# A change to a kernel

A Trainium2 kernel in raw Bass. Each change is traced through the code before it is run; then its result is given, and at the end why.

## The inputs

From the reference program:

~~~python
kernel_name = 'mk_flamingo_gated_d2_seqx_r4_040c79'
~~~

The reference program's inputs, by name, type and shape:

~~~text
x: float32 [2, 1024, 256]
ctx_768: float32 [2, 154, 192]
g_xattn: float32 [2]
g_ffn: float32 [2]
L0_xattn_Wq: float32 [256, 1024]
L0_xattn_Wk: float32 [192, 1024]
L0_xattn_Wv: float32 [192, 1024]
L0_xattn_Wo: float32 [1024, 256]
L0_xattn_bo: float32 [256]
L0_ffn_W1: float32 [8, 256, 1024]
L0_ffn_b1: float32 [8, 1024]
L0_ffn_W2: float32 [8, 512, 256]
L0_ffn_b2: float32 [8, 256]
L0_ffn_Wr: float32 [256, 8]
L0_ffn_br: float32 [8]
L1_xattn_Wq: float32 [256, 1024]
L1_xattn_Wk: float32 [192, 1024]
L1_xattn_Wv: float32 [192, 1024]
L1_xattn_Wout: float32 [1024, 256]
L1_xattn_bout: float32 [256]
L1_ffn_cn_w1: float32 [256, 256]
L1_ffn_cn_b1: float32 [256]
L1_ffn_cn_w2: float32 [256, 128]
L1_ffn_cn_b2: float32 [128]
L1_ffn_cn_w3: float32 [128, 64]
L1_ffn_cn_b3: float32 [64]
L1_ffn_cn_w4: float32 [64, 1]
L1_ffn_cn_b4: float32 [1]
L1_ffn_gc_w1: float32 [256, 128]
L1_ffn_gc_b1: float32 [128]
L1_ffn_gc_w2: float32 [128, 64]
L1_ffn_gc_b2: float32 [64]
L1_ffn_gc_w3: float32 [64, 1]
L1_ffn_gc_b3: float32 [1]
L1_ffn_adaptive_range: float32 [1]
~~~

## The kernel

This version passes the check below. Parts that the changes do not touch are left out, as marked.

~~~python
from contextlib import ExitStack
import numpy as np
import concourse.bass as bass
from concourse import mybir
F32 = mybir.dt.float32
F32R = mybir.dt.float32r
U32 = mybir.dt.uint32
ALU = mybir.AluOpType
ACT = mybir.ActivationFunctionType
AX = mybir.AxisListType
P = 128
EPS = 1e-5
# ... lines 13 to 25 left out
def flamingo(nc, t_in, out):
    B, S, D = t_in["x"].shape
    T = B * S
    NT = T // P
    DK = D // P
# ... lines 31 to 34 left out
    NC = INNER // P
    E, _, H2 = t_in["L0_ffn_W1"].shape
    H = H2 // 2
# ... lines 38 to 43 left out
    STEPS = 4 * NT
# ... lines 45 to 51 left out
    with ExitStack() as ctx:
        def sb(name, shape, dt=F32):
            return ctx.enter_context(nc.sbuf_tensor(name, shape, dt))
        sems = {}
        def sem(name):
            if name not in sems:
                sems[name] = ctx.enter_context(nc.semaphore(name))
            return sems[name]
        banks = ctx.enter_context(nc.psum_tensor("banks", [P, 8, 512], F32))
# ... lines 61 to 78 left out
        before = sb("before", [P, P])
        def split_parts(offset, **shapes):
            with ExitStack() as place:
                if offset:
                    place.enter_context(nc.sbuf_tensor("before_" + "_".join(shapes), [P, offset], F32))
                return [place.enter_context(nc.sbuf_tensor(n, shape, F32R)) for n, shape in shapes.items()]
# ... lines 85 to 135 left out
        reg_a.at = Q_AT + 2 * NC * PAIR + 10 * PAIR
# ... lines 137 to 140 left out
        reg_a.at = Q_AT
# ... lines 142 to 144 left out
        reg_a.at = 0
# ... lines 146 to 148 left out
        reg_a.at = Q_AT + NB * DK * BLK
# ... lines 150 to 162 left out
        reg_b.at = 0
        xn_all = reg_b.part(NT * D, "p (t d) -> p t d", t=NT)
        reg_b.at = 0
# ... lines 166 to 172 left out
        reg_b.at = 6 * INNER + NC * D - 2 * H
        xeT = reg_b.buffer[:, reg_b.at - 4 * H:reg_b.at - 4 * H + 4 * D].rearrange("p (r k n) -> p r k n", r=4, k=DK)
        F16 = mybir.dt.float16
        reg_b.at = NT * D
# ... lines 177 to 179 left out
        reg_b.at = 6 * INNER + NC * D
# ... lines 181 to 186 left out
        reg_b.at = 8704 - E * 2 * HK
        b1 = reg_b.part(E * 2 * HK, "p (e m) -> p e m", e=E)
        at = [0]
# ... lines 190 to 220 left out
        Wr = sb("Wr", [P, DK, E])
        br = sb("br", [P, E])
        logits = sb("logits", [P, NT, E])
# ... lines 224 to 250 left out
        y_slots = nc.dram_tensor("y_slots", [SLOTS * P, D], F32, kind="Internal").ap()
        row_of = slot_part[:, 0].rearrange("p c t -> p (c t)")
        start_of = slot_part[:, 1].rearrange("p c t -> p (c t)")
        negmax = sb("negmax", [P, 2, 4])
        sums = sb("sums", [P, 2, 4])
        recip = sb("recip", [P, 2, 4])
        scores = banks[:, 0:4, :].rearrange("p (r u) n -> p r u n", r=2)
        probsT_ps = banks[:, 4:6, :].rearrange("p u n -> p (u n)")
        o_ps = banks[:, 6, :]
        misc_ps = banks[:, 7, :]
        block = ctx.enter_context(nc.Block())
        def finals(eng, *names_counts):
            for name, count in names_counts:
                eng.wait_ge(sem(name), count)
        def load_keys_values(eng, layer):
            for w, dst, name in (("Wk", (Wk, Wk1)[layer], "wk_in0"), ("Wv", (Wv, Wv1)[layer], "wv_in0")):
                src = t_in[f"L{layer}_xattn_{w}"].rearrange("(k p) n -> p k n", p=CK)
                eng.dma_start(dst, src).then_inc(sem("kv_in1" if layer else name), 16)
        def load_attention(eng, layer):
            n = f"L{layer}_xattn_"
            eng.dma_start((Wq, Wq1)[layer], t_in[n + "Wq"].rearrange("(k p) n -> p k n", p=P)).then_inc(sem("qo_in1" if layer else "wq_in0"), 16)
            wo = ("Wo", "Wout")[layer]
            eng.dma_start((Wo, Wo1)[layer], t_in[n + wo].rearrange("(c p) n -> p c n", p=P)).then_inc(sem("qo_in1" if layer else "wo_in0"), 16)
        def load_bias(eng, layer):
            bo = ("bo", "bout")[layer]
            eng.dma_start(gated_bo[:], t_in[f"L{layer}_xattn_{bo}"].partition_broadcast(P)).then_inc(sem("bo_in"), 16)
        def kv_units():
            units = [("k", c, 0) for c in range(NC)]
            units += [("v", b, half) for b in range(2) for half in range(2)]
            units += [("r", b, half) for b in range(2) for half in range(2)]
            return units
        KV0 = len(kv_units())
        def kv_bank(n):
            return banks[:, n % 4] if n < NC else banks[:, 4 + (n - NC) % 3]
        def pe_kv(pe, kinds):
            pe.wait_ge(sem("wk_in0"), 16)
            for n, (kind, a, half) in enumerate(kv_units()):
                if kind not in kinds:
                    continue
                if n == NC:
                    pe.wait_ge(sem("wv_in0"), 16)
                    pe.wait_ge(sem("rem_ready"), 2)
                if n >= (4 if n < NC else NC + 3):
                    pe.wait_ge(sem("kv_sb"), n - (3 if n < NC else 2))
                bank = kv_bank(n)
                for k in range(2):
                    if kind == "k":
                        o, l, r = bank[:, 0:KEYS], Wk[:, k, a * P:(a + 1) * P], ctxT[:, k, :]
                    else:
                        r = Wv[:, k, half * 512:(half + 1) * 512]
                        start = a * NKEY
                        l = ctxT[:, k, start:start + P] if kind == "v" else ctx_rem[:, k, a, :]
                        o = bank
                    mm = pe.matmul(o, l, r, start=(k == 0), stop=(k == 1))
                mm.then_inc(sem("kv_ps"), 1)
        def dve_kv(dve, L, kinds):
            for n, (kind, a, half) in enumerate(kv_units()):
                if kind not in kinds:
                    continue
                dve.wait_ge(sem("kv_ps"), n + 1)
                bank = kv_bank(n)
                if kind == "k":
                    for i in range(2):
                        rows = slice(64 * i, 64 * i + 64)
                        last = dve.tensor_scalar_mul(K0[rows, :, a, i * NKEY:(i + 1) * NKEY],
                                                     bank[rows, 0:KEYS].rearrange("p (b n) -> p b n", b=2), L.scale)
                elif kind == "v":
                    for i in range(2):
                        last = dve.tensor_copy(
                            V[:, a, half * 4:half * 4 + 4, i, i * 64:(i + 1) * 64],
                            bank.rearrange("p (c i n) -> p c i n", c=4, i=2)[:, :, i, :])
                else:
                    for j in range(L.hs):
                        rows = slice(L.rw * j, L.rw * (j + 1))
                        blk = (2 * j) // L.hs
                        col = (j * L.dh) % P
                        for g in range(2):
                            last = dve.tensor_copy(
                                V[rows, a, half * 4 + 2 * g + blk, 2, col:col + L.dh],
                                bank[rows, (g * L.hs + j) * L.dh:(g * L.hs + j + 1) * L.dh])
# ... lines 331 to 338 stand in the diff
                if n == 0:
                    pe.wait_ge(sem("kv_in1"), 32)
                if kind == "k" and a == 0:
                    pe.wait_ge(sem("ctx_shifted"), 1)
                if KV1_FREE[n]:
                    pe.wait_ge(sem("kv1_raw"), KV1_FREE[n])
                keys = slice(a % 2 * 2 * P, a % 2 * 2 * P + KEYS)
                bank = banks[:, KV1_BANKS[n]]
                for k in range(2):
                    if kind == "k":
                        mm = pe.matmul(bank[:, 0:KEYS], Wk1[:, k, a * P:(a + 1) * P], ctx_shifted[:, k, keys],
                                       start=(k == 0), stop=(k == 1))
                    else:
                        left = ctxT[:, k, a * P:(a + 1) * P] if kind == "v" else ctx_rem1[:, k, :]
                        mm = pe.matmul(bank, left, Wv1[:, k, half * 512:(half + 1) * 512], start=(k == 0), stop=(k == 1))
                mm.then_inc(sem("kv1_ps"), 1)
        def act_kv1(act, units):
            for n in units:
                kind, a, half = KV1_UNITS[n]
                act.wait_ge(sem("kv1_ps"), n + 1)
                bank = banks[:, KV1_BANKS[n]]
                if kind == "k":
                    last = act.activation(K1[:, a, :], bank[:, 0:KEYS], ACT.Copy, scale=L1.scale)
                elif kind == "v":
                    last = act.copy(V1[:, half * 4:half * 4 + 4, a, :], bank.rearrange("p (c n) -> p c n", c=4))
                else:
                    act.wait_ge(sem("v_zero"), 1)
                    for j in range(2):
                        rows = slice(64 * j, 64 * j + 64)
                        last = act.copy(V1[rows, half * 4 + j:half * 4 + 4:2, 2, :],
                                        bank[rows, :].rearrange("p (g j n) -> p g j n", g=2, j=2)[:, :, j, :])
                last.then_inc(sem("kv1_raw"), 1)
        def bodies(eng, L, emit):
            for first, end, peeled, before, batch, after in L.bodies:
                if peeled:
                    emit(first, first == 0, end == NT // 2, before, batch, after)
                else:
                    with eng.Fori(first, end) as i:
                        emit(i, False, False, before, batch, after)
        def pair_bodies(eng, L, emit):
            for first, end, peeled in L.bodies:
                if peeled:
                    emit(first, first == 0, end == PAIRS)
                else:
                    with eng.Fori(first, end) as i:
                        emit(i, False, False)
        def pe_split(pe, o, left, right, start, stop):
            pe.matmul(o, left[0], right[0], start=start, stop=False)
            pe.matmul(o, left[0], right[1], start=False, stop=False)
            return pe.matmul(o, left[1], right[0], start=False, stop=stop)
        def pe_scores(pe, s, g, r, b):
            for u in range(2):
                c, o = 2 * g + u, scores[:, g % 2, u, 0:KEYS]
                mm = pe.matmul(o, q[:, r, c, :], K0[:, b, c, :], start=True, stop=True)
            mm.then_inc(sem("s_ps"), 1)
        def pe_transpose_x(pe, src):
            for k in range(DK):
                mm = pe.transpose(misc_ps[:, k * P:(k + 1) * P], src[:, k * P:(k + 1) * P], ident[:])
            mm.then_inc(sem("xt_ps"), 1)
        def pe_q(pe, r, half):
            for c in range(4):
                for k in range(DK):
                    mm = pe.matmul(misc_ps[:, c * P:(c + 1) * P], Wq[:, k, (4 * half + c) * P:(4 * half + c + 1) * P],
                                   xT[:, r, k, :], start=(k == 0), stop=(k == DK - 1))
            mm.then_inc(sem("q_ps"), 1)
        def pe_probsT(pe, g):
            for m in range(5):
                mm = pe.transpose(probsT_ps[:, m * P:(m + 1) * P], normed[:, g % 2, m * P:(m + 1) * P], ident[:])
            mm.then_inc(sem("pt_ps"), 1)
        def pe_pv(pe, g, b):
            for u in range(2):
                for i in range(3):
                    m = 2 * u + i if i < 2 else 4
                    mm = pe.matmul(o_ps[:, u * P:(u + 1) * P], V[:, b, 2 * g + u, i, :],
                                   probsT[:, g % 2, m * P:(m + 1) * P], start=(i == 0), stop=(i == 2))
            mm.then_inc(sem("o_ps"), 1)
        def pe_out(pe, r):
            for c in range(NC):
                mm = pe_split(pe, misc_ps[:, 0:D], (oT0_high[:, r, c, :], oT0_low[:, r, c, :]),
                              (Wo0_high[:, c, :], Wo0_low[:, c, :]), c == 0, c == NC - 1)
# ... lines 419 to 535 left out
        def pe_pairs(pe):
            t0, s0 = NT, STEPS
            pe.wait_ge(sem("xn_ready"), t0 + 2)
# ... lines 539 to 545 left out
            def emit(i, first, last):
# ... lines 547 to 594 left out
                if not first:
                    pe.wait_ge(sem("y_done"), t0 + 2 * i - 1)
# ... lines 597 to 603 left out
                if not last:
                    if first:
                        pe.wait_ge(sem("q2_sb"), 4)
                    else:
                        pe.wait_ge(sem("y_done"), t0 + 2 * i)
                    pe.wait_ge(sem("xn_ready"), t0 + 2 * i + 4)
# ... lines 610 to 633 left out
            pe.wait_ge(sem("y_done"), t0 + NT - 2)
# ... lines 635 to 755 left out
        def add_y(dve, L, t, r, y):
            t0 = NT * L.index
            dve.wait_ge(sem("y_ps"), t0 + t + 1)
            dve.wait_ge(sem("xb_ready"), t0 + t + 1)
            dve.scalar_tensor_tensor(tile_of(x, t), y, gates[:, L.index:L.index + 1],
                                     x_biased[:, r, :], ALU.mult, ALU.add).then_inc(sem("y_done"), 1)
        def last_stats(dve, L):
            t0 = NT * L.index
            for t in (NT - 2, NT - 1):
                dve.wait_ge(sem("y_done"), t0 + t + 1)
                stats_of(dve, t, "out")
            for t in (NT - 2, NT - 1):
                aggregate(dve, t, "out", t0 + t + 1, t == NT - 1)
        def dve_pairs(dve):
            t0, s0 = NT, STEPS
# ... lines 771 to 814 left out
            def emit(i, first, last):
                for n in range(8):
# ... lines 817 to 822 left out
                    if n in (5, 7) and not first:
                        dve.wait_ge(sem("y_done"), t0 + 2 * i + n // 2 - 3)
                    if n == 6 and not first:
                        dve.wait_ge(sem("stats_out"), t0 + 2 * i - 1)
                    if n == 0 and not (first or is_body(i, 1)):
                        dve.wait_ge(sem("stats_out"), t0 + 2 * i - 2)
# ... lines 829 to 865 left out
            dve.wait_ge(sem("stats_out"), t0 + NT - 2)
# ... lines 867 to 998 left out
        def x_and_bias(pool, t0, t, r, y_done):
            pool.wait_ge(sem("xn_ready"), t0 + t + 1)
# ... lines 1001 to 1010 left out
                    t = 2 * i + r
                    for g in range(4):
                        s = 4 * t + g
                        pool.wait_ge(sem("recip_ready"), s + 1)
                        if not (first and r == 0 and g < 2):
                            pool.wait_ge(sem("pt_ps"), s - 1)
                        pr = probs[:, g % 2, :].rearrange("p (j n) -> p j n", j=L.hs)
                        whole = normed[:, g % 2, 0:512].rearrange("p (j n) -> p j n", j=L.hs)
                        rest = normed[:, g % 2, 512:640].rearrange("p (j n) -> p j n", j=L.hs)
                        rc = recip[:, g % 2, 0:L.hs].unsqueeze(2)
                        split = L.chunks * P
                        pool.tensor_tensor(whole, pr[:, :, 0:split], rc.broadcast_to([P, L.hs, split]), ALU.mult)
                        pool.tensor_tensor(rest, pr[:, :, split:L.width], rc.broadcast_to([P, L.hs, L.rw]),
                                           ALU.mult).then_inc(sem("p_norm"), 1)
                        if first and r == 0 and g // 2 == 0:
                            pool.wait_ge(sem("Wo_high"), 1)
                            pool.wait_ge(sem("kv_ps"), KV0)
                            part = slice(g % 2 * NC // 2, (g % 2 + 1) * NC // 2)
                            pool.tensor_tensor(Wo0_low[:, part], Wo[:, part], Wo0_high[:, part].bitcast(F32),
                                               ALU.subtract).then_inc(sem("Wo_split"), 1)
                        if g == 3 and not first:
                            pool_rstd(pool, t - 2, 1, "out", t - 1, slot=r)
                        if g == 2:
                            x_and_bias(pool, 0, t, r, None if first else t - 1)
            pool.wait_ge(sem("eps_ready"), 1)
            pool_rstd(pool, 0, 4, "in", 1)
            pool.wait_ge(sem("gates_ready"), 1)
            gate_bias(pool, 0)
            pool_rstd(pool, 4, NT - 4, "in", 2)
            pool.wait_ge(sem("gbo_ready"), 1)
            bodies(pool, L, emit)
            pool_rstd(pool, NT - 2, 2, "out", OUT)
        def pool_pairs(pool):
            t0, s0 = NT, STEPS
            def emit(i, first, last):
                for n in range(8):
                    s, t, r, g = 8 * i + n, 2 * i + n // 4, n // 4, n % 4
                    gathering = not isinstance(t, int) or t + 5 < NT
                    pool.wait_ge(sem("recip_ready"), s0 + s + 1)
                    if g == 1 and gathering:
                        pool.wait_ge(sem("slot_now_ready"), t + 6)
                    rc = recip[:, n % 2, 0:2].unsqueeze(2).broadcast_to([P, 2, 320])
                    pool.tensor_tensor(probs1[:, n % 2], probs1[:, n % 2], rc, ALU.mult).then_inc(sem("p_norm"), 1)
                    if g == 0 and (not isinstance(t, int) or 1 <= t <= NT - 4):
                        pool_rstd(pool, t + 3, 1, "in", t + 4, slot=3 - r)
                    if g == 0 and gathering:
                        slots_now(pool, t + 5, 1 - r, t + 4)
                    if g == 1 and gathering:
                        gather(pool, t + 5, 1 - r)
                    if n in (5, 7):
                        x_and_bias(pool, t0, 2 * i + n // 2 - 2, n // 2 - 2, None if first else t0 + 2 * i + n // 2 - 3)
                    if n == 1 and not (first or is_body(i, 1)):
                        pool_rstd(pool, 2 * i - 3, 1, "out", OUT + 2 * i - 2, slot=1)
                    if n == 7 and not first:
                        pool_rstd(pool, 2 * i - 2, 1, "out", OUT + 2 * i - 1, slot=0)
            gate_bias(pool, 1)
            pool_rstd(pool, 2, 2, "in", 4)
            pool.wait_ge(sem("gbo_ready"), 2)
            pair_bodies(pool, L1, emit)
            pool_rstd(pool, NT - 3, 1, "out", OUT + NT - 2, slot=1)
            pool.wait_ge(sem("coupling_in"), 16 * LOADS)
            pool.tensor_copy(cw1_high[:], cw1).then_inc(sem("cw1_high"), 1)
            pool.wait_ge(sem("cw1_high"), 1)
            pool.tensor_tensor(cw1_low[:], cw1, cw1_high[:].bitcast(F32), ALU.subtract).then_inc(sem("cw1_split"), 1)
            pool_rstd(pool, NT - 2, 2, "out", 2 * OUT)
        def pe_routing(pe):
            pe.wait_ge(sem("y_done"), NT)
            pe.wait_ge(sem("wr_in"), 48)
            pe.transpose(banks[:, 5, 0:E * 2 * HK], b1_rows, ident[0:E * 2 * HK, 0:E * 2 * HK]).then_inc(sem("b1_ps"), 1)
            pe_kv1(pe, (0, 1))
            pe.wait_ge(sem("b1_ready"), 1)
            for n in range(NT + 3):
                if n < NT:
                    pe.wait_ge(sem("xe_ready"), n + 1)
                    if n >= 4:
                        pe.wait_ge(sem("xet_sb"), n - 3)
                    for k in range(DK):
                        mm = pe.transpose(banks[:, n % 4, k * P:(k + 1) * P], xn_all[:, n, k * P:(k + 1) * P], ident[:])
                    mm.then_inc(sem("xet_ps"), 1)
                if n >= 3:
# ... lines 1091 to 1108 stand in the diff
                    pe.wait_ge(sem("in_row_ready"), n // 8 + 1)
                mm = pe.matmul(banks[:, 6, 0:SLOTS], in_row[:, n, :], numbered[:, n, :], start=(n == 0),
                               stop=(n == TOP * NT - 1))
            mm.then_inc(sem("token_ps"), 1)
            pe_kv1(pe, range(2 + NC + 2, len(KV1_UNITS)))
        def pool_routing(pool):
            pool.memset(V1[:, :, 2, :], 0.0).then_inc(sem("v_zero"), 1)
            pool.memset(L1_raw[:, PIECES * PIECE - 8:PIECES * PIECE], 0.0)
            pool.wait_ge(sem("in_tile_ready"), 1)
            for c in range(TOP):
                n = slice(c * NT, (c + 1) * NT)
                pool.tensor_tensor(numbered[:, n], in_tile[:, n], token_id.unsqueeze(2).broadcast_to([P, NT, SLOTS]),
                                   ALU.mult).then_inc(sem("numbered_ready"), 1)
        def dve_routing(dve):
            steps = [0]
            def link(ins):
                steps[0] += 1
                ins.then_inc(sem("route_step"), 1)
                dve.wait_ge(sem("route_step"), steps[0])
            dve.tensor_copy(iota_row16, iota_row).then_inc(sem("iota16_ready"), 1)
            dve.wait_ge(sem("rstd_out"), OUT)
            for t in range(NT):
                dve.tensor_scalar(xn_all[:, t, :], x[:, t, :], mean_var[:, t, 0:1], rstd[:, t:t + 1],
                                  ALU.subtract, ALU.mult).then_inc(sem("xe_ready"), 1)
# ... lines 1133 to 1139 stand in the diff
                link(last)
                for t in range(t0, t0 + 4):
                    last = dve.max_index(top_at[:, t, :], top[:, t, :], logits[:, t, :])
                link(last)
                link(dve.tensor_copy(top_atf[:, at], top_at[:, at, 0:TOP]))
                for c in range(TOP):
                    last = dve.tensor_tensor(chosen[:, c, at], iota_e[:].unsqueeze(1).broadcast_to([P, 4, E]),
                                             top_atf[:, at, c].unsqueeze(2).broadcast_to([P, 4, E]), ALU.is_equal)
                link(last)
                dve.tensor_tensor(either[:, at], chosen[:, 0, at], chosen[:, 1, at], ALU.add)\
                    .then_inc(sem("either_ready"), 1)
            dve.tensor_tensor(weight[:, 0, :], top[:, :, 1], top[:, :, 0], ALU.subtract).then_inc(sem("margin_ready"), 1)
            dve.wait_ge(sem("rank_ps"), 1)
            link(dve.tensor_copy(totals[:], banks[:, 5, 0:NT * E].rearrange("p (t e) -> p t e", t=NT)))
            for e in range(E):
                last = dve.tensor_tensor_scan(upto[:, :, e], ones[:, 0:NT], totals[:, :, e], 0.0, ALU.mult, ALU.add)
            link(last)
            link(dve.tensor_tensor(tiles_cmp[:], upto[:, NT - 1, :].unsqueeze(2).broadcast_to([P, E, NT]),
                                   iota_t[:].unsqueeze(1).broadcast_to([P, E, NT]), ALU.is_gt))
            link(dve.tensor_reduce(tiles_of[:], tiles_cmp[:], AX.X, ALU.add))
            link(dve.tensor_tensor_scan(tiles_end[:], ones[:, 0:E], tiles_of[:], 0.0, ALU.mult, ALU.add))
            link(dve.tensor_tensor(owner_cmp, iota_s[0:1, :].unsqueeze(2).broadcast_to([1, SLOTS, E]),
                                   tiles_end[0:1, :].unsqueeze(1).broadcast_to([1, SLOTS, E]), ALU.is_ge))
            link(dve.tensor_reduce(owner_f[:], owner_cmp, AX.X, ALU.add))
            dve.tensor_scalar(owner[:], owner_f[:], float(E - 1), None, ALU.min).then_inc(sem("owner_ready"), 1)
            link(dve.tensor_tensor(tiles_base[:], tiles_end[:], tiles_of[:], ALU.subtract))
            link(dve.tensor_tensor(place_i[:], upto[:], totals[:], ALU.subtract))
            link(dve.tensor_tensor(place[:], place_i[:], banks[:, 4, 0:NT * E].rearrange("p (t e) -> p t e", t=NT), ALU.add))
            link(dve.scalar_tensor_tensor(place_i[:], tiles_base[:].unsqueeze(1).broadcast_to([P, NT, E]), float(P),
                                          place[:], ALU.mult, ALU.add))
            for c in range(TOP):
                link(dve.tensor_tensor(place[:], chosen[:, c], place_i[:], ALU.mult))
                link(dve.tensor_reduce(slot_f[:, c, :], place[:], AX.X, ALU.add))
            link(dve.tensor_copy(slot[:], slot_f[:]))
            link(dve.tensor_scalar(slot_low[:], slot[:], P - 1, None, ALU.bitwise_and))
            dve.tensor_copy(slot_part[:, 0], slot_low[:]).then_inc(sem("row_ready"), 1)
            dve.wait_ge(sem("row_ready"), 1)
            link(dve.tensor_tensor(slot_part[:, 1], slot_f[:], slot_part[:, 0], ALU.subtract))
            dve.tensor_tensor(in_tile, slot_start.unsqueeze(1).broadcast_to([P, TOP * NT, SLOTS]),
                              start_of.unsqueeze(2).broadcast_to([P, TOP * NT, SLOTS]), ALU.is_equal)\
                .then_inc(sem("in_tile_ready"), 1)
            dve.wait_ge(sem("iota16_ready"), 1)
            for n in range(TOP * NT):
                rows = dve.tensor_scalar(in_row[:, n], iota_row16, row_of[:, n:n + 1], None, ALU.is_equal)
                if n % 8 == 7:
                    rows.then_inc(sem("in_row_ready"), 1)
            dve.wait_ge(sem("token_ps"), 1)
            dve.tensor_copy(token_of[:], banks[:, 6, 0:SLOTS]).then_inc(sem("token_ready"), 1)
            dve.wait_ge(sem("margin_exp"), 1)
            link(dve.tensor_scalar_add(weight[:, 2, :], weight[:, 1, :], 1.0))
            link(dve.reciprocal(weight[:, 0, :], weight[:, 2, :]))
            link(dve.tensor_scalar_mul(weight[:, 2, :], weight[:, 0, :], gates[:, 2:3]))
            dve.tensor_tensor(weight[:, 3, :], weight[:, 1, :], weight[:, 2, :], ALU.mult).then_inc(sem("weight_ready"), 1)
        def act_routing(act):
            act.wait_ge(sem("b1_ps"), 1)
            act.copy(b1, banks[:, 5, 0:E * 2 * HK].rearrange("p (e m) -> p e m", e=E)).then_inc(sem("b1_ready"), 1)
            act_kv1(act, (0, 1))
            for t in range(NT):
                act.wait_ge(sem("xet_ps"), t + 1)
# ... lines 1199 to 1205 stand in the diff
            act.activation(table[:, 0:1], zero_eps[:, 0:1], ACT.Silu)
        ROUNDS = SLOTS // RING
        def slot_bodies(eng, emit):
            emit(0)
            with eng.Fori(1, ROUNDS - 2) as i:
                emit(i)
            emit(ROUNDS - 2)
            emit(ROUNDS - 1)
        def is_tile(j):
            return not isinstance(j, int) or j < SLOTS
        def body_tiles(i):
            return [(RING * i + r, r) for r in range(RING)]
        def owner_of(eng, j):
            return eng.value_load(owner[0:1, j:j + 1] if isinstance(j, int) else owner[0:1, bass.ds(j, 1)],
                                  min_val=0, max_val=E - 1)
        def after(r, n):
            return (r + n) % RING, (r + n) // RING
        def sp_experts(sp):
            ys = y_slots.rearrange("(j p) d -> p j d", p=P)
            w1 = t_in["L0_ffn_W1"].rearrange("e (k p) n -> p e k n", p=P)
            w2 = t_in["L0_ffn_W2"].rearrange("e (k p) n -> p e k n", p=P)
            def load_w1(j, r):
                e = owner_of(sp, j)
                sp.dma_start(W1[:, r], w1[:, bass.ds(e, 1)].rearrange("p a k n -> p (a k) n")).then_inc(sem(f"w1_in{r}"), 16)
            def load_w2(j, r):
                e = owner_of(sp, j)
                sp.dma_start(W2[:, r], w2[:, bass.ds(e, 1)].rearrange("p a k n -> p (a k) n")).then_inc(sem(f"w2_in{r}"), 16)
            sp.wait_ge(sem("owner_ready"), 1)
            for j in range(RING):
                load_w1(j, j)
            sp.wait_ge(sem("kv1_ps"), len(KV1_UNITS))
            for j in range(RING):
                load_w2(j, j)
            sp.wait_ge(sem("hg_ps"), 1)
            load_w1(RING, 0)
            def emit(i):
                for j, r in body_tiles(i):
                    if is_tile(j + 4):
                        sp.wait_ge(sem("hg_ps"), j + 2)
                        load_w1(j + 4, after(r, 1)[0])
                    sp.wait_ge(sem("ey_sb"), j + 1)
                    sp.dma_start(tile_of(ys, j), y_slot[:, r]).then_inc(sem(f"ey_out{r}"), 16)
                    if is_tile(j + RING):
                        load_w2(j + RING, r)
            slot_bodies(sp, emit)
        def pe_experts(pe):
            pe.wait_ge(sem("owner_ready"), 1)
            pe.wait_ge(sem("token_ready"), 1)
            def turn_x(r, i):
                pe.wait_ge(sem(f"xg_in{r}"), 16 * (i + 1))
                for k in range(DK):
                    mm = pe.transpose(misc_ps[:, k * P:(k + 1) * P], xg[:, r, k * P:(k + 1) * P], ident[:])
                mm.then_inc(sem("xgt_ps"), 1)
            def hidden(r, i):
                pe.wait_ge(sem(f"w1_in{r}"), 16 * (i + 1))
                for part in range(2):
                    for m in range(HK):
                        cols = slice(part * H + m * P, part * H + (m + 1) * P)
                        for k in range(DK):
                            mm = pe.matmul(banks[:, 2 * r + part, m * P:(m + 1) * P], W1[:, r, k, cols], xgT[:, r, k, :],
                                           start=(k == 0), stop=(k == DK - 1))
                    mm.then_inc(sem("hg_ps" if part else "ha_ps"), 1)
            pe.wait_ge(sem("kv1_raw"), len(KV1_UNITS) - 2)
            turn_x(0, 0)
            pe.wait_ge(sem("xgt_sb"), 1)
            hidden(0, 0)
            turn_x(1, 0)
            pe.wait_ge(sem("kv1_raw"), len(KV1_UNITS))
            def emit(i):
                for j, r in body_tiles(i):
                    if is_tile(j + 1):
                        pe.wait_ge(sem("xgt_sb"), j + 2)
                        hidden(after(r, 1)[0], i + after(r, 1)[1])
                    if is_tile(j + 2):
                        turn_x(after(r, 2)[0], i + after(r, 2)[1])
                    pe.wait_ge(sem("W2_low"), j + 1)
                    pe.wait_ge(sem("act_low"), j + 1)
                    if not (isinstance(j, int) and j == 0):
                        pe.wait_ge(sem("ey_sb"), j)
                    for k in range(HK):
# ... lines 1286 to 1289 left out
        def act_experts(act):
# ... lines 1291 to 1294 left out
            def silu(j, r):
                e = owner_of(act, j)
                act.wait_ge(sem("ha_ps"), j + 1)
                for m in range(HK):
                    last = act.activation(a_act[:, r, m, :], banks[:, 2 * r, m * P:(m + 1) * P], ACT.Silu,
# ... lines 1300 to 1320 left out
            act.wait_ge(sem("kv1_raw"), len(KV1_UNITS))
# ... lines 1322 to 1335 left out
        def dve_experts(dve):
# ... lines 1337 to 1339 left out
            def gated(j, r):
# ... lines 1341 to 1343 left out
                for m in range(HK):
                    last = dve.scalar_tensor_tensor(act_sum[:, r, m, :], banks[:, 2 * r + 1, m * P:(m + 1) * P],
# ... lines 1346 to 1441 left out
        def pe_stage(pe, kind, j, c):
            if kind == "turn":
# ... lines 1444 to 1447 left out
                for k in range(DK):
                    for t in range(4):
                        mm = pe.transpose(banks[:, 2 * j + k, t * P:(t + 1) * P],
                                          cur[:, 4 * j + t, k * P:(k + 1) * P], ident[:])
                mm.then_inc(sem("turn_ps"), 1)
            elif kind == "l1":
                pe.wait_ge(sem("turn_sb"), NB * c + j + 1)
                for m in range(2):
                    for k in range(DK):
                        cols = slice(m * P, (m + 1) * P)
                        mm = pe_split(pe, banks[:, 2 * j + m, :], (cw1_high[:, k, cols], cw1_low[:, k, cols]),
                                      (curT_high[:, j, k, :], curT_low[:, j, k, :]), k == 0, k == DK - 1)
                mm.then_inc(sem("l1_ps"), 1)
            elif kind == "l2":
                pe.wait_ge(sem("l1_sb"), NB * c + j + 1)
                for k in range(2):
                    mm = pe.matmul(banks[:, 2 * j, :], cw2[:, k, :], h1T[:, j, k, :], start=(k == 0), stop=(k == 1))
                mm.then_inc(sem("l2_ps"), 1)
            elif kind == "l3":
                pe.wait_ge(sem("l2_sb"), NB * c + j + 1)
                pe.matmul(banks[0:64, 2 * j + 1, :], cw3, h2T[:, j, :], start=True, stop=True).then_inc(sem("l3_ps"), 1)
            else:
                pe.wait_ge(sem("l3_sb"), NB * c + j + 1)
                for t in range(4):
                    mm = pe.matmul(banks[:, 2 * j, t:t + 1], h3T[0:64, j, t * P:(t + 1) * P], cw4, start=True, stop=True)
                mm.then_inc(sem("l4_ps"), 1)
        def pe_coupling(pe):
            def global_layer(n):
                o = banks[:, 2 * NB - 1, 2 * n:2 * n + 2]
# ... lines 1477 to 1499 left out
        def act_stage(act, kind, j, c):
            if kind == "turn":
                act.wait_ge(sem("turn_ps"), NB * c + j + 1)
                act.copy(curT_high[:, j], banks[:, 2 * j:2 * j + 2, :]).then_inc(sem("turn_high"), 1)
            elif kind == "l1":
                act.wait_ge(sem("l1_ps"), NB * c + j + 1)
                for m in range(2):
                    a = act.activation(h1T[:, j, m, :], banks[:, 2 * j + m, :], ACT.Gelu, bias=cb1[:, m:m + 1])
                a.then_inc(sem("l1_sb"), 1)
            elif kind == "l2":
                act.wait_ge(sem("l2_ps"), NB * c + j + 1)
                act.activation(h2T[:, j, :], banks[:, 2 * j, :], ACT.Gelu, bias=cb2).then_inc(sem("l2_sb"), 1)
            elif kind == "l3":
                act.wait_ge(sem("l3_ps"), NB * c + j + 1)
                act.activation(h3T[0:64, j, :], banks[0:64, 2 * j + 1, :], ACT.Gelu, bias=cb3).then_inc(sem("l3_sb"), 1)
            else:
                act.wait_ge(sem("l4_ps"), NB * c + j + 1)
                act.activation(tf[:, 4 * j:4 * j + 4], banks[:, 2 * j, 0:4], ACT.Tanh, bias=half_b4,
                               scale=0.5).then_inc(sem("tf_ready"), 1)
        def act_coupling(act):
            act.wait_ge(sem("coupling_in"), 16 * LOADS)
            act.wait_ge(sem("halves_ready"), 1)
            def global_layer(n):
                dst, rows, bias = ((g1, P, gb1), (g2, 64, gb2), (g3, P, half_gb3))[n]
                src = banks[0:rows, 2 * NB - 1, 2 * n:2 * n + 2]
# ... lines 1525 to 1538 left out
        def turned_rest(dve, j, c):
            turned = banks[:, 2 * j:2 * j + 2, :]
# ... lines 1541 to 1637 left out
        def _(sp):
# ... lines 1639 to 1649 left out
            sp.dma_start(Wr[:], t_in["L0_ffn_Wr"].rearrange("(k p) e -> p k e", p=P)).then_inc(sem("wr_in"), 16)
# ... lines 1651 to 1720 left out
        def _(dve):
            dve.wait_ge(sem("ctxT_ps"), 1)
            dve.tensor_copy(ctxT[:, :, :], banks[0:CK, 0:2, 0:KEYS]).then_inc(sem("ctxT_ready"), 1)
# ... lines 1724 to 1741 left out
        def _(pe):
            pe.wait_ge(sem("ctx_in"), 32)
            pe.wait_ge(sem("ident_ready"), 1)
            for k in range(2):
                for r in range(3):
                    n = P if r < 2 else KEYS - 256
                    mm = pe.transpose(banks[0:CK, k, r * P:r * P + n], ctx_rows[0:n, r, k * CK:(k + 1) * CK],
# ... lines 1749 to 1756 left out
_INS = ["x", "ctx_768", "g_xattn", "g_ffn"] + [f"L0_xattn_{n}" for n in ("Wq", "Wk", "Wv", "Wo", "bo")] \
    + [f"L0_ffn_{n}" for n in ("W1", "b1", "W2", "b2", "Wr", "br")] \
# ... lines 1759 to 1775 left out
~~~

## The check

Each version is built for the chip and then run in the instruction-level simulator with its race detector on. The run must end, and the outputs must be finite and agree with the reference within bounds. A version can fail by a data race, a semaphore race, a deadlock, NaN or inf, wrong values, a read of memory that it has not written, or a refusal by the build. The simulator fills memory that was never written with NaN and refuses most reads of bytes that still belong to an earlier tile.

## Change 1, to the kernel above

~~~diff
--- before.py
+++ after.py
@@ -331,8 +331,10 @@
                 last.then_inc(sem("kv_sb"), 1)
         KV1_UNITS = [("v", 0, 0), ("v", 0, 1)] + [("k", c, 0) for c in range(NC)] + [("v", 1, 0), ("v", 1, 1)] + \
             [("r", 0, half) for half in range(2)]
-        KV1_BANKS = (6, 7) + 2 * (0, 1, 2, 3) + (7, 0) + (4, 5)
-        KV1_FREE = (0, 0) + (0, 0, 0, 0, 3, 4, 5, 6) + (2, 7) + (0, 0)
+        KV1_BANKS = (6, 7) + 4 * (6, 7) + (0, 1) + (4, 5)
+        KV1_FREE = (0, 0) + tuple(range(1, NC + 1)) + (0, 0) + (0, 0)
+        def key_unit(n):
+            return (2 + (n - 3) // 2,) if n >= 3 and n % 2 and (n - 3) // 2 < NC else ()
         def pe_kv1(pe, units):
             for n in units:
                 kind, a, half = KV1_UNITS[n]
@@ -1091,18 +1093,20 @@
                     t = n - 3
                     pe.wait_ge(sem("xet_sb"), t + 1)
                     if t in (8, 12):
-                        pe.wait_ge(sem("kv1_raw"), t // 4 - 1)
+                        pe.wait_ge(sem("either_ready"), t // 4 - 1)
                     for k in range(DK):
-                        mm = pe.matmul(banks[:, 4 + t // 4, t * E:(t + 1) * E], xeT[:, t % 4, k, :], Wr[:, k, :],
+                        mm = pe.matmul(banks[:, 4 + t // 4 % 2, t * E:(t + 1) * E], xeT[:, t % 4, k, :], Wr[:, k, :],
                                        start=(k == 0), stop=(k == DK - 1), skip_group_check=True)
                     mm.then_inc(sem("logit_ps"), 1)
+                if key_unit(n):
+                    pe_kv1(pe, key_unit(n))
             pe.wait_ge(sem("either_ready"), NT // 4)
             pe.wait_ge(sem("before_ready"), 1)
             pe.matmul(banks[:, 4, 0:NT * E], before[:], either.rearrange("p t e -> p (t e)"), start=True, stop=True)
             pe.matmul(banks[:, 5, 0:NT * E], ones[:], either.rearrange("p t e -> p (t e)"), start=True, stop=True)\
                 .then_inc(sem("rank_ps"), 1)
             pe.wait_ge(sem("xet_sb"), NT)
-            pe_kv1(pe, range(2, 2 + NC + 2))
+            pe_kv1(pe, range(2 + NC, 2 + NC + 2))
             for n in range(TOP * NT):
                 if n % 8 == 0:
                     pe.wait_ge(sem("numbered_ready"), n // NT + 1)
@@ -1133,7 +1137,7 @@
             for t0 in range(0, NT, 4):
                 at = slice(t0, t0 + 4)
                 dve.wait_ge(sem("logit_ps"), t0 + 4)
-                link(dve.tensor_tensor(logits[:, at], banks[:, 4 + t0 // 4, t0 * E:(t0 + 4) * E].rearrange("p (t e) -> p t e", t=4),
+                link(dve.tensor_tensor(logits[:, at], banks[:, 4 + t0 // 4 % 2, t0 * E:(t0 + 4) * E].rearrange("p (t e) -> p t e", t=4),
                                        br[:, :].unsqueeze(1).broadcast_to([P, 4, E]), ALU.add))
                 for t in range(t0, t0 + 4):
                     last = dve.max(top[:, t, :], logits[:, t, :])
@@ -1199,7 +1203,10 @@
                 if t >= 4:
                     act.wait_ge(sem("logit_ps"), t - 3)
                 act.copy(xeT[:, t % 4], banks[:, t % 4, 0:D].rearrange("p (k n) -> p k n", k=DK)).then_inc(sem("xet_sb"), 1)
-            act_kv1(act, range(2, 2 + NC + 2))
+                act_kv1(act, key_unit(t))
+            for n in range(NT, NT + 3):
+                act_kv1(act, key_unit(n))
+            act_kv1(act, range(2 + NC, 2 + NC + 2))
             act.wait_ge(sem("margin_ready"), 1)
             act.activation(weight[:, 1, :], weight[:, 0, :], ACT.Exp).then_inc(sem("margin_exp"), 1)
             act_kv1(act, range(2 + NC + 2, len(KV1_UNITS)))
~~~

### Trace

1. The hunks, in order.
 - Hunk 1: `KV1_BANKS` and `KV1_FREE` are rewritten, and `key_unit(n)` is added. It touches PSUM banks 0, 1, 4, 5, 6, 7 and the `kv1_raw` thresholds.
 - Hunk 2 (PE): the wait at t = 8 and 12 goes from `kv1_raw` to `either_ready`. Logits move from banks 4 to 7 onto banks 4 and 5. Key units are issued inside the tile loop, and the later call covers only units 10 and 11.
 - Hunk 3 (DVE): the logits read follows to `4 + t0 // 4 % 2`.
 - Hunk 4 (ACT): key units are evacuated inside the tile loop and in a tail n = NT..NT+2, then units 10 and 11.

2. Sizes. The old logits bank `4 + t // 4` with waits at t = 8 and 12 implies NT = 16. `Wv[:, k, half * 512:(half + 1) * 512]` over two halves gives INNER = 1024, so NC = 8. `KV1_UNITS` has 2 + 8 + 2 + 2 = 14 entries. New banks: units 0,1 → 6,7; units 2..9 → 6,7,6,7,6,7,6,7; units 10,11 → 0,1; units 12,13 → 4,5. That is 14 entries. New FREE is (0,0), 1..8, (0,0), (0,0), also 14.

3. `key_unit` by hand: n = 3 → 2, 5 → 3, 7 → 4, 9 → 5, 11 → 6, 13 → 7, 15 → 8, 17 → 9. For n = 18 (even) it is empty, and for n = 1 it is empty too. PE runs n = 0..18, so all eight key units are issued in order. ACT covers t = 0..15 (units 2 to 8) and then n = 16, 17, 18 (unit 9). Both sides use the order 0,1,2..9,10,11,12,13, so `kv1_ps >= n + 1` matches one increment per unit.

4. Question: is bank reuse among the key units guarded? Unit 2 (bank 6) waits `kv1_raw >= 1`, which is unit 0's evacuation. Unit 3 (bank 7) waits 2, unit 1's. Unit 8 (bank 6) waits 7, meaning units 0..6, and unit 6 was the last on bank 6. Unit 9 waits 8, covering unit 7. Each reuse is two units behind and the threshold n - 1 covers it.

5. Question: can PE and ACT wait on each other? At n = 3 PE transposes tile 3, does logits for t = 0 (`xet_sb >= 1`), then unit 2 with `kv1_raw >= 1`, which ACT gave before its loop. ACT at t = 3 copies tile 3 and then waits `kv1_ps >= 3`. At t = 4 ACT needs `logit_ps >= 1`, given at n = 3. At t = 15 ACT needs `logit_ps >= 12`, given at n = 14, and then unit 8's `kv1_ps >= 9`, given at n = 15. At n = 17 PE needs `kv1_raw >= 8`, unit 7, which ACT evacuates at t = 13. The printed waits form no cycle. The producer of `ctx_shifted` is left out.

6. Logits banks. t = 8..11 return to bank 4 under `either_ready >= 1`. DVE increments `either_ready` for group 0 after `link(dve.tensor_tensor(logits[:, at], banks[:, 4 + t0 // 4 % 2, ...` has completed, so the read of bank 4 is done. t = 12 waits for 2, covering group 1's read of bank 5. Group 0 needs only `logit_ps >= 4`, met at n = 6, so PE at n = 11 is not stuck. The columns `t * E` stay disjoint. Each tile's k loop ends before the next start flag, so clearing the bank's written bits does not break an open sum. The rank matmuls into banks 4 and 5 wait `either_ready >= 4`, after all those reads.

7. `b1` in bank 5: PE waits `b1_ready` before the tile loop, so the first logits of t = 4 come after ACT's copy out.

8. Units 10 and 11 go to banks 0 and 1 with no FREE wait. Those banks last held transposes n = 12 and 13, which ACT copied out; `pe.wait_ge(sem("xet_sb"), NT)` stands just before. That closes it for the transposes.

9. Question: who else writes bank 6? The token product does: `pe.matmul(banks[:, 6, 0:SLOTS], in_row[:, n, :], numbered[:, n, :], ...`. In the earlier version the only key or value unit in bank 6 was unit 0, and PE had waited `kv1_raw` well past it. Now unit 8 is the last occupant. Its reader is ACT's `act.activation(K1[:, a, :], bank[:, 0:KEYS], ACT.Copy, ...)`, which raises `kv1_raw` to 9. So PE needs `kv1_raw >= 9`, or some other path from that ACT instruction, before token matmul n = 0.

10. PE's waits between unit 8 and the token matmul:
 - `xet_sb >= 16`: ACT posts this from the t = 15 copy, which stands before `act_kv1(act, key_unit(t))` for t = 15, i.e. before unit 8's read.
 - unit 9: `kv1_raw >= 8`, one short of unit 8.
 - `either_ready >= 4`, `before_ready`.
 - units 10 and 11: `if KV1_FREE[n]` is false for both, so no wait. The removed entries held (2, 7), and no threshold of 9 stands anywhere in the new list.
 - `numbered_ready` and `in_row_ready`.

11. Could the last two carry the order through another engine? `numbered_ready` comes from the pool after `in_tile_ready`, a DVE increment. `in_row_ready` is DVE's. In `dve_routing` the waits before them are `rstd_out`, `logit_ps`, `rank_ps`, `row_ready`, `iota16_ready` and its own `route_step`. The `logit_ps` and `rank_ps` increments come from PE, whose newest knowledge of ACT is `kv1_raw` 8 and `xet_sb` 16. `margin_exp` is waited on only after `token_ps`. So no chain passes through ACT's unit 8 read.

12. Hence ACT's read of bank 6 (unit 8) and PE's first token write into bank 6 are unordered. SLOTS columns from 0 overlap columns 0:KEYS, so the same bytes are involved. The Trainium skill, on PSUM, says the hardware does not arbitrate a TensorE write against a ScalarE read of one bank and quadrant, and that such accesses must be guarded by semaphore per bank. Time makes the overlap unlikely, since a long DVE chain lies between, but duration is no ordering.

13. Remaining places. Unit 9's bank 7 is next written by `turn_x`, after `kv1_raw >= 12`. Banks 0 and 1 are next used by `hidden(0, 0)`, also after that wait. Units 12 and 13 on banks 4 and 5 follow the token loop, whose `in_row_ready` comes after DVE's reads of both. Whether K1's earlier write overlaps a live buffer depends on layout lines left out, so no finding rests there. New operands keep the same engines and memories.

14. Weighing: no deadlock or build refusal appears in the printed lines. The values would likely come out right by timing. The missing guard on bank 6 exists on every schedule as an unordered pair, so a race detector that follows semaphore order should report ACT's unit 8 read against PE's token write. The forecast is a data race.

Verdict before the run: it fails with a data race (chance of passing: 14 in 100).

### Result

The version failed with a data race.

~~~text
PsumBankConflict: PSUM bank conflict (core 0): PE WRITE(banks) and the earlier Activation READ(banks) both use PSUM bank 6, partitions 0-31, and nothing orders them: the earlier instruction is Activation instruction #460 and engine PE is only synchronized with Activation instructions through #459.
Prior Instruction I-2389 : ACT Activation wait:S[kv1_ps]>=9 out=[dt.float32@W1_set+13712:[[16384, 128], [1, 308]]] in=[dt.float32@banks_set+3072:[[4096, 128], [1, 308]], 0, 0.13258252147247768, 0] func=ActivationFunctionType.Copy  update:S[kv1_raw]++1
Current Instruction I-8298 :  PE Matmult wait:S[in_row_ready]>=1 out=[dt.float32@banks_set+3072:[[4096, 128], [1, 39]]] in=[dt.float16@region_b_set+12288:[[17408, 128], [1, 39]], dt.float16@region_b_set+8192:[[17408, 128], [1, 128]]] start_tensor_calc=True stop_tensor_calc=False tile_size=(128, 128) tile_position=(0, 0) 
~~~

## Trying a fix

Steps 9 to 12 found this: Activation #460 is unit 8's read of bank 6 (`kv1_ps` >= 9), while PE, ordered only through #459, writes the first token product, I-8298. One repair is to make PE wait for `kv1_raw` 9, directly before the token loop.

~~~diff
--- before.py
+++ after.py
@@ -1108,4 +1108,5 @@
             pe.wait_ge(sem("xet_sb"), NT)
             pe_kv1(pe, range(2 + NC, 2 + NC + 2))
+            pe.wait_ge(sem("kv1_raw"), NC + 1)
             for n in range(TOP * NT):
                 if n % 8 == 0:
~~~

With NC = 8 the wait asks for 9, the increment carried by unit 8's read, so every token matmul follows that read. ACT reaches it after unit 8's matmul and needs nothing that PE issues later, so no cycle forms. Bank 7 and banks 0 and 1 are reused only after `kv1_raw` 12. The remaining risk is a hidden fault later in the run, or the earlier writes of `K1`, whose layout is left out. Chance of passing: 88 in 100.

The patched version passed the check.

The run confirms that the wait for 9 orders the bank 6 pair and that no deadlock follows; the patched version was not run on a chip. It cures the fault, and the only order that it adds is the one that bank 6 needs: the token matmuls after unit 8's read. "directly before the token loop" is not a must: a `KV1_FREE` entry of 9 for unit 10 or 11 would also do. "reused only after `kv1_raw` 12" holds once units 9 to 11 are issued; unit 9 itself reuses bank 7 after 8.

## Why change 1 failed

The deciding rule is the one that the Trainium skill gives on PSUM: two engines on one bank and quadrant need a semaphore between them. That page gives wrong data and an error if they overlap; the long DVE chain makes overlap on a chip unlikely (not run). Before the change no key unit used bank 6, and units 10 and 11 waited for 2 and 7, past unit 0, the only ACT read there in routing.

The trace in hindsight. Steps 9 to 12 decided it, and they hold; the message confirms the pair and the bank, and its count agrees with step 10. The patched version, which adds one wait only, settles that no deadlock, wrong value or overlap of K1 follows from the other hunks in the simulator; step 5's producer of `ctx_shifted` and step 13's K1 layout rested on left-out lines. What step 14 says of the values without the wait was not shown, since the run stopped at the race.

To carry over. When work is moved to other PSUM banks and its waits are rewritten, take each bank's last reader and find the semaphore count by which the bank's next writer, even one in unchanged code, knows that read is finished.
